# A change to a kernel

A Trainium2 kernel in Tile for eight cores. Each change is traced through the code before it is run; then its result is given, and at the end why.

## The inputs

From the reference program:

~~~python
kernel_name = 'mk_early_fusion_d1_tok_img256_r4_fdeaf4'
~~~

The reference program's inputs, by name, type and shape, before any split over the cores:

~~~text
x: bfloat16 [8, 64, 128, 64]
txt: bfloat16 [8, 32, 64]
L0_tok_W: bfloat16 [64, 1152]
L0_attn_w_qkv: bfloat16 [192, 64]
L0_attn_w_proj: bfloat16 [64, 64]
L0_attn_b_proj: bfloat16 [64]
L0_ffn_gate_w: bfloat16 [64, 8]
L0_ffn_gate_b: bfloat16 [8]
L0_ffn_W1: bfloat16 [8, 64, 128]
L0_ffn_b1: bfloat16 [8, 128]
L0_ffn_W2: bfloat16 [8, 128, 64]
L0_ffn_b2: bfloat16 [8, 64]
~~~

## The kernel

This version passes the check below. Lines that stand in the diff are not repeated here, as marked.

~~~python
import numpy as np
import concourse.bass as bass
import concourse.tile as tile
from concourse import mybir
F32 = mybir.dt.float32
F16 = mybir.dt.float16
BF16 = mybir.dt.bfloat16
I32 = mybir.dt.int32
# ... lines 9 to 14 stand in the diff
def kernel(tc, ins, outs):
    nc = tc.nc
    x, txt = ins["x"], ins["txt"]
    out = outs[0]
    p = np.arange(16)[None, :]
# ... lines 20 to 98 stand in the diff
        h_sb = cp.tile([128, 9, 64], F32, name="h_sb")
        h1 = cp.tile([128, 9, 64], F32, name="h1")
        obs = {
            0: cp.tile([128, 5, 64], BF16, name="ob0"),
            2: cp.tile([128, 2, 64], BF16, name="ob2"),
# ... lines 104 to 120 stand in the diff
                    nc.vector.tensor_copy(dst, src)
                else:
                    nc.scalar.copy(dst, src)
# ... lines 124 to 179 stand in the diff
            nc.tensor.matmul(qk_t[:, 32:64], lhsT=wk2, rhs=tcols, start=True, stop=True)
            for h in range(4):
                r = slice(32 * h, 32 * h + 32)
# ... lines 183 to 281 stand in the diff
            nc.vector.reciprocal(rc[0:P, 0:4 * n], ov[:, :, 16])
            on = wk.tile([128, 4, 64], F16, name=f"on{c}", tag="on")
# ... lines 284 to 303 stand in the diff
            z = wk.tile([128, 4, 8], F32, name=f"z{c}", tag="z")
# ... lines 305 to 310 stand in the diff
            nc.vector.tensor_scalar(dn[0:P, 0:n], th[0:P, 0:n], -1.0, 1.0, op0=ALU.mult, op1=ALU.add)
            nc.vector.reciprocal(dn[0:P, 0:n], dn[0:P, 0:n])
            nc.vector.scalar_tensor_tensor(th[0:P, 0:n], th[0:P, 0:n], 1.0, dn[0:P, 0:n], op0=ALU.add, op1=ALU.mult)
            sm = wk.tile([128, 4], F32, name=f"sm{c}", tag="sm")
            nc.vector.tensor_reduce(sm[0:P, 0:n], th[0:P, 0:n], axis=AX.X, op=ALU.add)
            nc.vector.reciprocal(sm[0:P, 0:n], sm[0:P, 0:n])
            nc.vector.tensor_tensor(th[0:P, 0:n], th[0:P, 0:n], mk[0:P, 0:n], op=ALU.mult)
# ... lines 318 to 360 stand in the diff
            F = 320 if c == 0 else 64 * n
            every = cp.tile([128, 8, F], BF16, name=f"every{c}")
            with tc.collective(replica_groups=[list(range(8))], shared_outs=[every[:]], sems=1) as cc:
                (recv,) = cc.sems
                inc = cc.remote_dma_broadcast_einops(every[:], obs[c][:].rearrange("p t d -> p (t d)"), remote_sem=recv, repeat="R p f -> S p R f")
                cc.wait_inc(recv, inc, acquire=[every[:]])
            for q in range(n // 2):
                for a in range(2):
# ... lines 369 to 409 stand in the diff
~~~

## The check

Each version is built for the chip and then run in the instruction-level simulator with its race detector on. The run must end, and the outputs must be finite and agree with the reference within bounds. A version can fail by a data race, a semaphore race, a deadlock, NaN or inf, wrong values, a read of memory that it has not written, or a refusal by the build. The simulator fills memory that was never written with NaN and refuses most reads of bytes that still belong to an earlier tile. Tile gives a tile its slot at its first write; tiles of one tag take their slots in the order in which the code first writes them, while other ready work may be reordered; a deadlock over slots is found when the kernel is built.

## Change 1, to the kernel above

~~~diff
--- before.py
+++ after.py
@@ -9,6 +9,8 @@
 ALU = mybir.AluOpType
 ACTF = mybir.ActivationFunctionType
 AX = mybir.AxisListType
+ENG = mybir.EngineType
+SAFE = (74.0 / 64.0) ** 2
 def input_shard_spec():
     m = ("core_a", "core_b", "hbm")
     return {"x": (m, None, None, None), "txt": (m, None, None)}
@@ -20,79 +22,93 @@
     f = np.arange(9)[:, None]
     ang = 2 * np.pi * f * p / 16
     dft_np = np.concatenate([np.cos(ang) / 4, -np.sin(ang) / 4], 0).astype(np.float16)
-    const_np = np.zeros((128, 272), np.float16)
-    const_np[0:64, 144:208] = const_np[0:64, 208:272] = np.eye(64) - 1.0 / 64
+    const_np = np.zeros((128, 324), np.float16)
     const_np[:, 0:128] = np.eye(128)
-    const_np[0:18, 128:144] = dft_np
+    const_np[0:64, 128:192] = const_np[0:64, 192:256] = np.eye(64) - 1.0 / 64
+    const_np[0:64, 256:320] = np.kron(np.eye(4), np.ones((16, 16)))
+    const_np[0:64, 320:324] = np.kron(np.eye(4), np.ones((16, 1)))
+    c_dft = nc.inline_tensor(dft_np, name="c_dft")
     c_const = nc.inline_tensor(const_np, name="c_const")
     with (
         tc.sbuf_pool(name="const", bufs=1) as cp,
         tc.sbuf_pool(name="work", bufs=2) as wk,
-        tc.sbuf_pool(name="pp", bufs=5) as ppool,
+        tc.sbuf_pool(name="pp", bufs=4) as ppool,
         tc.psum_pool(name="ps", bufs=2) as ps,
         tc.psum_pool(name="pm", bufs=3) as pm,
         tc.psum_pool(name="po", bufs=1) as po,
+        tc.manual_schedule(engines={ENG.PE, ENG.Activation, ENG.DVE, ENG.SP}),
     ):
+        eps = cp.tile([128, 1], F32, name="eps")
+        nc.vector.memset(eps[:], 1e-5)
+        warm = cp.tile([128, 1], F32, name="warm")
+        nc.scalar.activation(warm[:], eps[:], ACTF.Sqrt)
+        dft = cp.tile([18, 16], F16, name="dft")
+        nc.sync.dma_start(out=dft[:], in_=c_dft[:, :])
         wf = cp.tile([18, 64, 64], BF16, name="wf")
         nc.sync.dma_start(out=wf[:], in_=ins["L0_tok_W"][:, :].rearrange("d (r c) -> r d c", r=18))
-        cst = cp.tile([128, 272], F16, name="cst")
-        nc.scalar.dma_start(out=cst[:], in_=c_const[:, :])
+        cst = cp.tile([128, 324], F16, name="cst")
+        nc.gpsimd.dma_start(out=cst[:], in_=c_const[:, :])
         ident = cst[:, 0:128]
-        dft = cst[0:18, 128:144]
-        cen = cst[0:64, 144:272]
+        cen = cst[0:64, 128:256]
+        hmask = cst[0:64, 256:320]
+        hsel = cst[0:64, 320:324]
+        wqkv = cp.tile([64, 3, 64], BF16, name="wqkv")
+        nc.gpsimd.dma_start(out=wqkv[:], in_=ins["L0_attn_w_qkv"][:, :].rearrange("(s r) c -> r s c", s=3))
+        tx = cp.tile([32, 64], BF16, name="tx")
+        nc.gpsimd.dma_start(out=tx[:], in_=txt[0])
         xs = cp.tile([128, 17, 4, 64], BF16, name="xs")
         xv = x[0].rearrange("c (n h j) v -> h c n (j v)", n=16, h=2, j=4)
         xsf = xs[:].rearrange("p n j v -> p n (j v)")
         for lo, hi in ((0, 5), (5, 9), (9, 16)):
             for h in range(2):
-                eng = nc.sync if h == 0 else nc.scalar
-                eng.dma_start(out=xsf[64 * h:64 * h + 64, lo:hi], in_=xv[h][:, lo:hi])
-        wqkv = cp.tile([64, 3, 64], BF16, name="wqkv")
-        nc.gpsimd.dma_start(out=wqkv[:], in_=ins["L0_attn_w_qkv"][:, :].rearrange("(s r) c -> r s c", s=3))
-        tx = cp.tile([32, 64], BF16, name="tx")
-        nc.gpsimd.dma_start(out=tx[:], in_=txt[0])
+                nc.sync.dma_start(out=xsf[64 * h:64 * h + 64, lo:hi], in_=xv[h][:, lo:hi])
+        w1r = cp.tile([64, 1024], BF16, name="w1r")
+        b1r = cp.tile([1, 1024], BF16, name="b1r")
+        nc.sync.dma_start(out=w1r[:].rearrange("k (e m) -> k e m", e=8), in_=ins["L0_ffn_W1"][:, :, :].rearrange("e k m -> k e m"))
+        nc.sync.dma_start(out=b1r[:].rearrange("k (e m) -> k e m", e=8), in_=ins["L0_ffn_b1"][:, :].unsqueeze(0))
         wpn = cp.tile([64, 64], BF16, name="wpn")
         nc.sync.dma_start(out=wpn[:], in_=ins["L0_attn_w_proj"][:, :])
         wpa = cp.tile([65, 64], BF16, name="wpa")
         nc.sync.dma_start(out=wpa[64:65, :], in_=ins["L0_attn_b_proj"][:].unsqueeze(0))
-        w1r = cp.tile([64, 1032], BF16, name="w1r")
-        b1r = cp.tile([1, 1032], BF16, name="b1r")
-        nc.gpsimd.dma_start(out=w1r[:, 0:1024].rearrange("k (e m) -> k e m", e=8), in_=ins["L0_ffn_W1"][:, :, :].rearrange("e k m -> k e m"))
-        nc.sync.dma_start(out=w1r[:, 1024:1032], in_=ins["L0_ffn_gate_w"][:, :])
-        nc.sync.dma_start(out=b1r[:, 0:1024].rearrange("k (e m) -> k e m", e=8), in_=ins["L0_ffn_b1"][:, :].unsqueeze(0))
-        nc.sync.dma_start(out=b1r[:, 1024:1032], in_=ins["L0_ffn_gate_b"][:].unsqueeze(0))
+        gwa = cp.tile([65, 8], BF16, name="gwa")
+        nc.sync.dma_start(out=gwa[0:64, :], in_=ins["L0_ffn_gate_w"][:, :])
+        nc.sync.dma_start(out=gwa[64:65, :], in_=ins["L0_ffn_gate_b"][:].unsqueeze(0))
         w2 = cp.tile([128, 8, 64], BF16, name="w2")
         nc.sync.dma_start(out=w2[:], in_=ins["L0_ffn_W2"][:, :, :].rearrange("e k m -> k e m"))
         b2 = cp.tile([8, 64], BF16, name="b2")
         nc.sync.dma_start(out=b2[:], in_=ins["L0_ffn_b2"][:, :])
-        eps = cp.tile([128, 1], F32, name="eps")
-        nc.vector.memset(eps[:], 1e-5)
-        warm = cp.tile([128, 1], F32, name="warm")
-        nc.scalar.activation(warm[:], eps[:], ACTF.Sqrt)
-        on64 = cp.tile([1, 128], BF16, name="on64")
-        nc.gpsimd.memset(on64[:], 1.0 / 64)
         wqT = cp.tile([64, 4, 32], BF16, name="wqT")
         wkT = cp.tile([64, 4, 32], BF16, name="wkT")
-        wvT = cp.tile([64, 64], BF16, name="wvT")
         nc.vector.memset(wqT[:], 0.0)
         nc.vector.memset(wkT[:], 0.0)
-        va = cp.tile([128, 8, 4, 17], F16, name="va")
-        nc.gpsimd.memset(va[:, :, :, 16:17], 1.0)
         vbd = cp.tile([128, 4, 17], F16, name="vbd")
         nc.vector.memset(vbd[:], 0.0)
         kbd = cp.tile([128, 4, 32], BF16, name="kbd")
         nc.vector.memset(kbd[:], 0.0)
         qbd = cp.tile([128, 4, 32], BF16, name="qbd")
         nc.vector.memset(qbd[:], 0.0)
+        nmx = cp.tile([128, 1056], BF16, name="nmx")
+        nc.vector.memset(nmx[:], 0.0)
+        kone = cp.tile([128, 1], F32, name="kone")
+        nc.vector.memset(kone[:], 0.0)
+        for h in range(4):
+            nc.vector.memset(kone[32 * h:32 * h + 1, :], 1.0)
+        on64 = cp.tile([1, 128], BF16, name="on64")
+        nc.gpsimd.memset(on64[:], 1.0 / 64)
+        va = cp.tile([128, 8, 4, 17], F16, name="va")
+        nc.gpsimd.memset(va[:, :, :, 16:17], 1.0)
         for h in range(4):
             nc.gpsimd.memset(vbd[32 * h:32 * h + 32, h, 16:17], 1.0)
-        identb = cp.tile([128, 128], BF16, name="identb")
-        nc.vector.tensor_copy(identb[:], ident)
+        wvT = cp.tile([64, 64], BF16, name="wvT")
+        for h in range(2):
+            nc.gpsimd.tensor_copy(xs[64 * h:64 * h + 64, 16], xs[64:128, 15, 3:4, :].to_broadcast([64, 4, 64]))
         oT = cp.tile([65, 1056], F16, name="oT")
         nc.gpsimd.memset(oT[64:65, :], 1.0)
+        x2g = cp.tile([65, 1056], F16, name="x2g")
+        nc.gpsimd.memset(x2g[64:65, :], 1.0)
+        identb = cp.tile([128, 128], BF16, name="identb")
         x2T = cp.tile([128, 1056], F16, name="x2T")
         w1c = cp.tile([128, 8, 128], F16, name="w1c")
-        gwc = cp.tile([64, 8], F16, name="gwc")
         hnT = cp.tile([64, 1056], F16, name="hnT")
         q_sb = cp.tile([128, 1024], BF16, name="q_sb")
         k_sb = cp.tile([128, 1024], BF16, name="k_sb")
@@ -104,17 +120,58 @@
             3: cp.tile([128, 2, 64], BF16, name="ob3"),
         }
         nc.gpsimd.memset(obs[0][:, 4, :], 0.0)
-        def misc(shape, dt, name, pool=None):
-            pool = pool or pm
-            return pool.tile(shape, dt, tag="s" if pool is ps else "m", name=name)
+        def misc(shape, dt, name):
+            return pm.tile(shape, dt, tag="m", name=name)
+        def stats(src, n, tag):
+            P = src.shape[0]
+            st = wk.tile([128, 4, 6], F32, name="st" + tag, tag="st")
+            mv = wk.tile([128, 4, 2], F32, name="mv" + tag, tag="mv", bufs=4)
+            for i in range(n):
+                nc.vector.bn_stats(st[:P, i, :], src[:, i, :])
+            for i in range(n):
+                nc.vector.bn_aggr(mv[:P, i, :], st[:P, i, :])
+            return mv
+        def rstd_act(mv, P, n, tag):
+            v = wk.tile([128, 4], F32, name="v" + tag, tag="v")
+            y = wk.tile([128, 4], F32, name="y" + tag, tag="y", bufs=4)
+            nc.scalar.activation(v[:P, :n], mv[:P, :n, 1], ACTF.Sqrt, bias=eps[:P])
+            nc.vector.reciprocal(y[:P, :n], v[:P, :n])
+            return y
+        def rstd_dve(mv, P, n, tag):
+            v = wk.tile([128, 4], F32, name="v" + tag, tag="v")
+            y = wk.tile([128, 4], F32, name="y" + tag, tag="y", bufs=4)
+            t = wk.tile([128, 4], F32, name="t" + tag, tag="t")
+            ti = wk.tile([128, 4], I32, name="ti" + tag, tag="ti")
+            nc.vector.tensor_scalar(v[:P, :n], mv[:P, :n, 1], 1e-5, None, op0=ALU.add)
+            nc.vector.tensor_scalar(ti[:P, :n], v[:P, :n].bitcast(I32), 1, None, op0=ALU.logical_shift_right)
+            nc.vector.tensor_scalar(y[:P, :n].bitcast(I32), ti[:P, :n], -1.0, float(0x5F3759DF), op0=ALU.mult, op1=ALU.add)
+            for _ in range(2):
+                nc.vector.tensor_tensor(t[:P, :n], y[:P, :n], y[:P, :n], op=ALU.mult)
+                nc.vector.scalar_tensor_tensor(t[:P, :n], t[:P, :n], -0.5, v[:P, :n], op0=ALU.mult, op1=ALU.mult)
+                nc.vector.scalar_tensor_tensor(y[:P, :n], t[:P, :n], 1.5, y[:P, :n], op0=ALU.add, op1=ALU.mult)
+            return y
+        def apply(src, dst, mv, y, i0, n):
+            P = src.shape[0]
+            for i in range(n):
+                d, sr = dst[:, i], src[:, i, :]
+                if len(d.shape) == 3:
+                    sr = sr.unsqueeze(1).to_broadcast([P, 2, 64])
+                nc.vector.tensor_scalar(d, sr, mv[:P, i0 + i, 0:1], y[:P, i0 + i:i0 + i + 1], op0=ALU.subtract, op1=ALU.mult)
+        def transposes(src, n, tag):
+            P = src.shape[0]
+            tp = misc([64, 512], F16, "tp" + tag)
+            for i in range(n):
+                nc.tensor.transpose(tp[:, i * P:(i + 1) * P], src[:, i, :], ident[0:P, 0:P])
+            return tp
         M = cp.tile([128, 2, 4, 64], F16, name="M")
         mp = misc([128, 32, 16], F32, "mp")
         for dd in range(32):
-            nc.tensor.matmul(mp[:, dd, :], lhsT=wf[:, 2 * dd:2 * dd + 2, :].rearrange("r a c -> r (a c)"), rhs=dft, start=True, stop=True)
+            nc.tensor.matmul(mp[:, dd, :], lhsT=wf[:, 2 * dd:2 * dd + 2, :].rearrange("r a c -> r (a c)"), rhs=dft[:], start=True, stop=True)
         mpv = mp[:].rearrange("p d (b h j) -> p h d b j", b=2, h=2, j=4)
-        Mv = M[:].rearrange("p b j (d t) -> p t d b j", t=2)
-        for d2 in range(2):
-            for h in range(2):
+        Mv = M[:].rearrange("p b j (d t) -> p t h d b j" if False else "p b j (d t) -> p t d b j", t=2)
+        nc.vector.tensor_copy(identb[:], ident)
+        for h in range(2):
+            for d2 in range(2):
                 src = mpv[64 * d2:64 * d2 + 64, h]
                 dst = Mv[64 * h:64 * h + 64, d2]
                 if d2 == 0:
@@ -124,56 +181,124 @@
         wt = misc([64, 4, 64], BF16, "wt")
         for s in range(3):
             nc.tensor.transpose(wt[:, s, :], wqkv[:, s, :], identb[0:64, 0:64])
-        nc.tensor.transpose(wt[:, 3, :], wpn[:], identb[0:64, 0:64])
         nc.vector.tensor_scalar(wqT[:, :, 1:17], wt[:, 0, :].rearrange("p (h d) -> p h d", h=4), 0.25, None, op0=ALU.mult)
         nc.vector.tensor_copy(wkT[:, :, 1:17], wt[:, 1, :].rearrange("p (h d) -> p h d", h=4))
-        nc.vector.tensor_copy(wvT[:], wt[:, 2, :])
-        nc.vector.tensor_copy(wpa[0:64, :], wt[:, 3, :])
-        def layernorm(src, dst, n, tag, act):
-            P = src.shape[0]
-            st = wk.tile([128, 4, 6], F32, name="st" + tag, tag="st")
-            mv = wk.tile([128, 4, 2], F32, name="mv" + tag, tag="mv")
-            for i in range(n):
-                nc.vector.bn_stats(st[:P, i, :], src[:, i, :])
-            for i in range(n):
-                nc.vector.bn_aggr(mv[:P, i, :], st[:P, i, :])
-            v = wk.tile([128, 4], F32, name="v" + tag, tag="v")
-            y = wk.tile([128, 4], F32, name="y" + tag, tag="y")
-            if act:
-                nc.scalar.activation(v[:P, :n], mv[:P, :n, 1], ACTF.Sqrt, bias=eps[:P])
-                nc.vector.reciprocal(y[:P, :n], v[:P, :n])
-                if tag == "f1":
-                    nc.scalar.activation(warm[:], v[:, 0:1], ACTF.Exp)
-            else:
-                t = wk.tile([128, 4], F32, name="t" + tag, tag="t")
-                ti = wk.tile([128, 4], I32, name="ti" + tag, tag="ti")
-                nc.vector.tensor_scalar(v[:P, :n], mv[:P, :n, 1], 1e-5, None, op0=ALU.add)
-                nc.vector.tensor_scalar(ti[:P, :n], v[:P, :n].bitcast(I32), 1, None, op0=ALU.logical_shift_right)
-                nc.vector.tensor_scalar(y[:P, :n].bitcast(I32), ti[:P, :n], -1.0, float(0x5F3759DF), op0=ALU.mult, op1=ALU.add)
-                for _ in range(2):
-                    nc.vector.tensor_tensor(t[:P, :n], y[:P, :n], y[:P, :n], op=ALU.mult)
-                    nc.vector.scalar_tensor_tensor(t[:P, :n], t[:P, :n], -0.5, v[:P, :n], op0=ALU.mult, op1=ALU.mult)
-                    nc.vector.scalar_tensor_tensor(y[:P, :n], t[:P, :n], 1.5, y[:P, :n], op0=ALU.add, op1=ALU.mult)
-            for i in range(n):
-                d, sr = dst[:, i], src[:, i, :]
-                if len(d.shape) == 3:
-                    sr = sr.unsqueeze(1).to_broadcast([P, 2, 64])
-                nc.vector.tensor_scalar(d, sr, mv[:P, i, 0:1], y[:P, i:i + 1], op0=ALU.subtract, op1=ALU.mult)
-        def transpose_to(dstT, c0, src, n, tag, pool=None):
-            P = src.shape[0]
-            tp = misc([64, 512], F16, "tp" + tag, pool)
-            for i in range(n):
-                nc.tensor.transpose(tp[:, i * P:(i + 1) * P], src[:, i, :], ident[0:P, 0:P])
-            nc.vector.tensor_copy(dstT[0:64, c0:c0 + n * P], tp[:, 0:n * P])
         wq2 = wqT[:].rearrange("p h d -> p (h d)")
         wk2 = wkT[:].rearrange("p h d -> p (h d)")
+        gr = misc([64, 2, 64], F32, "gr")
+        for i, w in enumerate((wqT, wkT)):
+            wd = cp.tile([64, 64], BF16, name=f"wd{i}")
+            nc.gpsimd.tensor_copy(wd[:].rearrange("p (h d) -> p h d", h=4), w[:, :, 1:17])
+            nc.tensor.matmul(gr[:, i, :], lhsT=wd[:], rhs=wd[:], start=True, stop=True)
+        nc.vector.tensor_copy(wvT[:], wt[:, 2, :])
+        nc.vector.tensor_copy(h_sb[0:32, 8, :], tx[:])
+        mvt = stats(h_sb[0:32, 8:9, :], 1, "t")
+        yt = rstd_act(mvt, 32, 1, "t")
+        hnt = wk.tile([32, 1, 64], F16, name="hnt", tag="hnt")
+        def tokens(c, hp, i0):
+            for t in range(2):
+                for a in range(2):
+                    k = 0
+                    for b in range(2):
+                        for j in range(4):
+                            nc.tensor.matmul(hp[64 * a:64 * a + 64, i0 + t, :], lhsT=xs[:, 4 * c + 2 * a + t + b, j, :], rhs=M[:, b, j, :], start=(k == 0), stop=(k == 7))
+                            k += 1
+        hp01 = misc([128, 4, 64], F32, "hp01")
+        tokens(0, hp01, 0)
+        tokens(1, hp01, 2)
+        gk = cp.tile([64, 64], F32, name="gk")
+        nc.vector.tensor_tensor(gk[:], gr[:, 1, :], hmask, op=ALU.mult)
+        nc.vector.tensor_tensor(gk[:], gr[:, 0, :], gk[:], op=ALU.mult)
+        rs = cp.tile([64, 1], F32, name="rs")
+        nc.vector.tensor_reduce(rs[:], gk[:], axis=AX.X, op=ALU.add)
+        hself = cp.tile([64, 4], F32, name="hself")
+        nc.gpsimd.tensor_copy(hself[:], hsel)
+        apply(h_sb[0:32, 8:9, :], hnt[:], mvt, yt, 0, 1)
+        fs = misc([1, 4], F32, "fs")
+        nc.tensor.matmul(fs[:], lhsT=rs[:], rhs=hself[:], start=True, stop=True)
+        fm = cp.tile([1, 1], F32, name="fm")
+        nc.vector.tensor_reduce(fm[:], fs[:], axis=AX.X, op=ALU.max)
+        flag = cp.tile([1, 1], I32, name="flag")
+        nc.vector.tensor_scalar(flag[:], fm[:], SAFE, None, op0=ALU.is_gt)
+        unsafe = nc.values_load(flag[0:1, 0:1], engines=(ENG.PE, ENG.DVE), min_val=0, max_val=1)
+        mv01 = stats(hp01[:], 4, "f01")
+        nc.scalar.copy(h_sb[:, 0:4, :], hp01[:])
+        y01 = rstd_act(mv01, 128, 4, "f01")
+        nc.scalar.activation(warm[:], eps[:], ACTF.Exp)
+        hn01 = wk.tile([128, 4, 64], F16, name="hn01", tag="hn")
+        apply(hp01[:], hn01[:], mv01, y01, 0, 4)
+        we = ps.tile([128, 2, 512], F32, tag="s", name="we")
+        for j in range(2):
+            nc.tensor.matmul(we[:, j, :], lhsT=cen, rhs=w1r[:, 512 * j:512 * j + 512], start=True, stop=False)
+            nc.tensor.matmul(we[:, j, :], lhsT=on64[:], rhs=b1r[:, 512 * j:512 * j + 512], start=False, stop=True)
+        nc.scalar.copy(w1c[:].rearrange("p e m -> p (e m)"), we[:].rearrange("p j m -> p (j m)"))
+        tpt = transposes(hnt[:], 1, "t")
+        nc.vector.tensor_copy(hnT[:, 1024:1056], tpt[:, 0:32])
+        def row_maxima():
+            hnB = cp.tile([64, 1056], F16, name="hnB")
+            qB = cp.tile([128, 1056], BF16, name="qB")
+            kB = cp.tile([128, 1056], BF16, name="kB")
+            hc = cp.tile([128, 2, 64], F32, name="hcB")
+            hb = cp.tile([128, 2, 64], F16, name="hbB")
+            for c in range(4):
+                hp = misc([128, 2, 64], F32, f"hpB{c}")
+                tokens(c, hp, 0)
+                nc.vector.tensor_copy(hc[:], hp[:])
+                mv = stats(hc[:], 2, f"B{c}")
+                y = rstd_dve(mv, 128, 2, f"B{c}")
+                apply(hc[:], hb[:], mv, y, 0, 2)
+                tp = transposes(hb[:], 2, f"B{c}")
+                nc.vector.tensor_copy(hnB[:, 256 * c:256 * c + 256], tp[:, 0:256])
+            nc.vector.tensor_copy(hnB[:, 1024:1056], hnT[:, 1024:1056])
+            for lo in (0, 352, 704):
+                qk = ps.tile([128, 2, 512], F32, tag="s", name=f"qkB{lo}")
+                nc.tensor.matmul(qk[:, 0, 0:352], lhsT=wq2, rhs=hnB[:, lo:lo + 352], start=True, stop=True)
+                nc.tensor.matmul(qk[:, 1, 0:352], lhsT=wk2, rhs=hnB[:, lo:lo + 352], start=True, stop=True)
+                nc.vector.tensor_copy(qB[:, lo:lo + 352], qk[:, 0, 0:352])
+                nc.vector.tensor_copy(kB[:, lo:lo + 352], qk[:, 1, 0:352])
+            nm = cp.tile([128, 4, 32], BF16, name="nmB")
+            nc.vector.memset(nm[:], 0.0)
+            ma = cp.tile([128, 2], F32, name="maB")
+            for t in range(9):
+                P = 32 if t == 8 else 128
+                for h in range(4):
+                    r = slice(32 * h, 32 * h + 32)
+                    lq = qB[r, 128 * t:128 * t + P]
+                    s = ps.tile([128, 2, 512], F32, tag="s", name=f"sB{t}_{h}")
+                    for j in range(2):
+                        nc.tensor.matmul(s[0:P, j, :], lhsT=lq, rhs=kB[r, 512 * j:512 * j + 512], start=True, stop=True)
+                    s2 = misc([128, 32], F32, f"sxB{t}_{h}")
+                    nc.tensor.matmul(s2[0:P], lhsT=lq, rhs=kB[r, 1024:1056], start=True, stop=True)
+                    nc.vector.tensor_reduce(ma[0:P, 0:1], s[0:P].rearrange("p a b -> p (a b)"), axis=AX.X, op=ALU.max)
+                    nc.vector.tensor_reduce(ma[0:P, 1:2], s2[0:P], axis=AX.X, op=ALU.max)
+                    nc.vector.tensor_tensor(ma[0:P, 0:1], ma[0:P, 0:1], ma[0:P, 1:2], op=ALU.max)
+                    nc.vector.tensor_scalar(nm[0:P, h, 0:1], ma[0:P, 0:1], -1.0, None, op0=ALU.mult)
+                nt = misc([128, 128], BF16, f"ntB{t}")
+                nc.tensor.transpose(nt[:, 0:P], nm[0:P].rearrange("p h d -> p (h d)"), identb[0:P, 0:P])
+                nc.vector.tensor_copy(nmx[:, 128 * t:128 * t + P], nt[:, 0:P])
+        with tc.If(unsafe > 0):
+            row_maxima()
+        def front_T(c, hn):
+            tp = transposes(hn, 2, f"f{c}")
+            nc.vector.tensor_copy(hnT[:, 256 * c:256 * c + 256], tp[:, 0:256])
+        def front_qk(c, act):
+            cols = slice(256 * c, 256 * c + 256)
+            qk = misc([128, 2, 256], F32, f"qk{c}")
+            nc.tensor.matmul(qk[:, 0, :], lhsT=wq2, rhs=hnT[:, cols], start=True, stop=True)
+            nc.tensor.matmul(qk[:, 1, :], lhsT=wk2, rhs=hnT[:, cols], start=True, stop=True)
+            if act:
+                nc.scalar.activation(k_sb[:, cols], qk[:, 1, :], ACTF.Identity, bias=kone[:])
+            nc.vector.tensor_tensor(q_sb[:, cols], qk[:, 0, :], nmx[:, cols], op=ALU.add)
+            if not act:
+                nc.vector.tensor_scalar(k_sb[:, cols], qk[:, 1, :], kone[:], None, op0=ALU.add)
+        def front_v(c):
+            vp = misc([128, 2, 64], F32, f"vp{c}")
+            for t in range(2):
+                nc.tensor.matmul(vp[:, t, :], lhsT=hnT[:, 256 * c + 128 * t:256 * c + 128 * t + 128], rhs=wvT[:], start=True, stop=True)
+            nc.vector.tensor_copy(va[:, 2 * c:2 * c + 2, :, 0:16], vp[:].rearrange("p t (h d) -> p t h d", h=4))
         kbd2 = kbd[:].rearrange("p h d -> p (h d)")
         qbd2 = qbd[:].rearrange("p h d -> p (h d)")
         def front_text():
-            nc.vector.tensor_copy(h_sb[0:32, 8, :], tx[:])
-            hnt = wk.tile([32, 1, 64], F16, name="hnt", tag="hnt")
-            layernorm(h_sb[0:32, 8:9, :], hnt[:], 1, "t", True)
-            transpose_to(hnT, 1024, hnt[:], 1, "t")
             qk_t = misc([128, 128], F32, "qk_t")
             tcols = hnT[:, 1024:1056]
             nc.tensor.matmul(qk_t[:, 0:32], lhsT=wq2, rhs=tcols, start=True, stop=True)
@@ -183,99 +308,103 @@
                 nc.tensor.matmul(qk_t[r, 64:80], lhsT=tcols, rhs=wvT[:, 16 * h:16 * h + 16], start=True, stop=True)
             for h in range(4):
                 r = slice(32 * h, 32 * h + 32)
-                nc.vector.tensor_copy(qbd[r, h, :], qk_t[r, 0:32])
-                nc.vector.tensor_copy(kbd[r, h, :], qk_t[r, 32:64])
+                nc.vector.tensor_tensor(qbd[r, h, :], qk_t[r, 0:32], nmx[r, 1024:1056], op=ALU.add)
+                nc.vector.tensor_scalar(kbd[r, h, :], qk_t[r, 32:64], kone[r], None, op0=ALU.add)
                 nc.vector.tensor_copy(vbd[r, h, 0:16], qk_t[r, 64:80])
-        def front(c):
-            pool = pm
-            if c == 3:
-                for h in range(2):
-                    nc.gpsimd.tensor_copy(xs[64 * h:64 * h + 64, 16], xs[64:128, 15, 3:4, :].to_broadcast([64, 4, 64]))
-            hp = misc([128, 2, 64], F32, f"hp{c}", pool)
-            for t in range(2):
-                for a in range(2):
-                    k = 0
-                    for b in range(2):
-                        for j in range(4):
-                            nc.tensor.matmul(hp[64 * a:64 * a + 64, t, :], lhsT=xs[:, 4 * c + 2 * a + t + b, j, :], rhs=M[:, b, j, :], start=(k == 0), stop=(k == 7))
-                            k += 1
-            hc = h_sb[:, 2 * c:2 * c + 2, :]
-            if c < 2:
-                nc.scalar.copy(hc, hp[:])
-            else:
-                nc.vector.tensor_copy(hc, hp[:])
-            hn = wk.tile([128, 2, 64], F16, name=f"hn{c}", tag="hn")
-            layernorm(hc, hn[:], 2, f"f{c}", c < 2)
-            transpose_to(hnT, 256 * c, hn[:], 2, f"f{c}", pool)
-            cols = hnT[:, 256 * c:256 * c + 256]
-            qk = misc([128, 2, 256], F32, f"qk{c}", pool)
-            nc.tensor.matmul(qk[:, 0, :], lhsT=wq2, rhs=cols, start=True, stop=True)
-            nc.tensor.matmul(qk[:, 1, :], lhsT=wk2, rhs=cols, start=True, stop=True)
-            if c < 2:
-                nc.scalar.copy(q_sb[:, 256 * c:256 * c + 256], qk[:, 0, :])
-            else:
-                nc.vector.tensor_copy(q_sb[:, 256 * c:256 * c + 256], qk[:, 0, :])
-            nc.vector.tensor_copy(k_sb[:, 256 * c:256 * c + 256], qk[:, 1, :])
-            vp = misc([128, 2, 64], F32, f"vp{c}", pool)
-            for t in range(2):
-                nc.tensor.matmul(vp[:, t, :], lhsT=hnT[:, 256 * c + 128 * t:256 * c + 128 * t + 128], rhs=wvT[:], start=True, stop=True)
-            nc.vector.tensor_copy(va[:, 2 * c:2 * c + 2, :, 0:16], vp[:].rearrange("p t (h d) -> p t h d", h=4))
+            wp = misc([64, 64], BF16, "wp")
+            nc.tensor.transpose(wp[:], wpn[:], identb[0:64, 0:64])
+            nc.vector.tensor_copy(wpa[0:64, :], wp[:])
+        def gen_front23():
+            hp23 = misc([128, 4, 64], F32, "hp23")
+            tokens(2, hp23, 0)
+            nc.vector.tensor_copy(h_sb[:, 4:6, :], hp23[:, 0:2, :])
+            yield
+            tokens(3, hp23, 2)
+            nc.vector.tensor_copy(h_sb[:, 6:8, :], hp23[:, 2:4, :])
+            mv = stats(h_sb[:, 4:8, :], 4, "f23")
+            yield
+            y = rstd_dve(mv, 128, 4, "f23")
+            hn = wk.tile([128, 4, 64], F16, name="hn23", tag="hn")
+            apply(h_sb[:, 4:8, :], hn[:], mv, y, 0, 4)
+            yield
+            yield
+            yield
+            for c in (2, 3):
+                front_T(c, hn[:, 2 * c - 4:2 * c - 2, :])
+                yield
+                front_qk(c, False)
+                yield
+                front_v(c)
+                yield
+            front_text()
         T0 = {0: 0, 2: 4, 3: 6, 1: 8}
         NT = {0: 4, 2: 2, 3: 2, 1: 1}
         COL = {0: 0, 2: 512, 3: 768, 1: 1024}
         o_ps = {}
         started = set()
-        def o_of(c):
+        def av(c, idx, lhsT, rhs):
             if c not in o_ps:
                 o_ps[c] = po.tile([128, 4, 4, 17], F32, tag="o", name=f"o{c}")
-            return o_ps[c]
-        def av(c, dst, lhsT, rhs):
-            nc.tensor.matmul(dst, lhsT=lhsT, rhs=rhs, start=c not in started, stop=False, skip_group_check=True)
+            nc.tensor.matmul(o_ps[c][idx], lhsT=lhsT, rhs=rhs, start=c not in started, stop=False, skip_group_check=True)
             started.add(c)
-        def attn(c, qt, nq, kts):
-            w = 128 * nq
-            for hp in range(2):
-                s = ps.tile([128, 2, 512], F32, tag="s", name=f"s{c}_{qt}_{kts[0]}_{hp}")
+        class Unit:
+            def __init__(self, c, qt, nq, kts, hp):
+                self.a = (c, qt, nq, kts, hp)
+            def S(self):
+                c, qt, nq, kts, hp = self.a
+                w = 128 * nq
+                self.s = ps.tile([128, 2, 512], F32, tag="s", name=f"s{c}_{qt}_{kts[0]}_{hp}")
                 for j in range(2):
                     r = slice(64 * hp + 32 * j, 64 * hp + 32 * j + 32)
                     for ki, kt in enumerate(kts):
-                        nc.tensor.matmul(s[:, j, w * ki:w * ki + w], lhsT=k_sb[r, 128 * kt:128 * kt + 128], rhs=q_sb[r, 128 * qt:128 * qt + w], start=True, stop=True)
-                pt = ppool.tile([128, 2, 512], BF16, tag="pt", name=f"p{c}_{qt}_{kts[0]}_{hp}")
-                nc.scalar.activation(pt[:], s[:], ACTF.Exp)
-                o = o_of(c)
+                        nc.tensor.matmul(self.s[:, j, w * ki:w * ki + w], lhsT=k_sb[r, 128 * kt:128 * kt + 128], rhs=q_sb[r, 128 * qt:128 * qt + w], start=True, stop=True)
+            def E(self):
+                c, qt, nq, kts, hp = self.a
+                self.p = ppool.tile([128, 2, 512], BF16, tag="pt", name=f"p{c}_{qt}_{kts[0]}_{hp}")
+                nc.scalar.activation(self.p[:], self.s[:], ACTF.Exp)
+            def AV(self):
+                c, qt, nq, kts, hp = self.a
+                w = 128 * nq
                 for j in range(2):
                     h = 2 * hp + j
                     for ki, kt in enumerate(kts):
                         for t in range(nq):
-                            av(c, o[:, qt + t - T0[c], h, :], pt[:, j, w * ki + 128 * t:w * ki + 128 * t + 128], va[:, kt, h, :])
-        def attn_txtkeys(c):
-            w = 128 * NT[c]
-            s = ps.tile([128, 512], F32, tag="s", name=f"sx{c}")
-            nc.tensor.matmul(s[:, 0:w], lhsT=kbd2, rhs=q_sb[:, COL[c]:COL[c] + w], start=True, stop=True)
-            pt = ppool.tile([128, 512], BF16, tag="pt", name=f"px{c}")
-            nc.scalar.activation(pt[:, 0:w], s[:, 0:w], ACTF.Exp)
-            for t in range(NT[c]):
-                av(c, o_of(c)[:, t, :, :], pt[:, 128 * t:128 * t + 128], vbd[:])
-        def attn_txtq():
-            c = 1
-            o = o_of(c)
-            s = ps.tile([128, 8, 128], F32, tag="s", name="st")
-            for kt in range(8):
-                nc.tensor.matmul(s[:, kt, :], lhsT=k_sb[:, 128 * kt:128 * kt + 128], rhs=qbd2, start=True, stop=True)
-            pt = ppool.tile([128, 8, 128], BF16, tag="pt", name="ptx")
-            nc.scalar.activation(pt[:], s[:], ACTF.Exp)
-            s2 = ps.tile([128, 128], F32, tag="s", name="stt")
-            nc.tensor.matmul(s2[:], lhsT=kbd2, rhs=qbd2, start=True, stop=True)
-            pt2 = ppool.tile([128, 128], BF16, tag="pt", name="ptt")
-            nc.scalar.activation(pt2[:], s2[:], ACTF.Exp)
-            for h in range(4):
+                            av(c, np.s_[:, qt + t - T0[c], h, :], self.p[:, j, w * ki + 128 * t:w * ki + 128 * t + 128], va[:, kt, h, :])
+        class TextKeys:
+            def __init__(self, c):
+                self.c = c
+            def S(self):
+                c = self.c
+                w = 128 * NT[c]
+                self.s = ps.tile([128, 512], F32, tag="s", name=f"sx{c}")
+                nc.tensor.matmul(self.s[:, 0:w], lhsT=kbd2, rhs=q_sb[:, COL[c]:COL[c] + w], start=True, stop=True)
+            def E(self):
+                w = 128 * NT[self.c]
+                self.p = ppool.tile([128, 512], BF16, tag="pt", name=f"px{self.c}")
+                nc.scalar.activation(self.p[:, 0:w], self.s[:, 0:w], ACTF.Exp)
+            def AV(self):
+                for t in range(NT[self.c]):
+                    av(self.c, np.s_[:, t, :, :], self.p[:, 128 * t:128 * t + 128], vbd[:])
+        class TextQueries:
+            def S(self):
+                self.s = ps.tile([128, 8, 128], F32, tag="s", name="st")
                 for kt in range(8):
-                    av(c, o[0:32, 0, h, :], pt[:, kt, 32 * h:32 * h + 32], va[:, kt, h, :])
-                av(c, o[0:32, 0, h, :], pt2[:, 32 * h:32 * h + 32], vbd[:, h, :])
-        cws, cwTs = {}, {}
+                    nc.tensor.matmul(self.s[:, kt, :], lhsT=k_sb[:, 128 * kt:128 * kt + 128], rhs=qbd2, start=True, stop=True)
+                self.s2 = misc([128, 128], F32, "stt")
+                nc.tensor.matmul(self.s2[:], lhsT=kbd2, rhs=qbd2, start=True, stop=True)
+            def E(self):
+                self.p = ppool.tile([128, 8, 128], BF16, tag="pt", name="ptx")
+                nc.scalar.activation(self.p[:], self.s[:], ACTF.Exp)
+                self.p2 = ppool.tile([128, 128], BF16, tag="ptt", name="ptt", bufs=1)
+                nc.scalar.activation(self.p2[:], self.s2[:], ACTF.Exp)
+            def AV(self):
+                for h in range(4):
+                    for kt in range(8):
+                        av(1, np.s_[0:32, 0, h, :], self.p[:, kt, 32 * h:32 * h + 32], va[:, kt, h, :])
+                    av(1, np.s_[0:32, 0, h, :], self.p2[:, 32 * h:32 * h + 32], vbd[:, h, :])
+        cws = {}
         def post(c):
             n, P, t0, col = NT[c], (32 if c == 1 else 128), T0[c], COL[c]
-            last = c == 3
             o = o_ps[c]
             rc = wk.tile([128, 16], F32, name=f"rc{c}", tag="rc")
             ov = o[0:P, 0:n].rearrange("p t h d -> p (t h) d")
@@ -284,20 +413,31 @@
             nc.vector.tensor_tensor(
                 on[0:P, 0:n].rearrange("p t (h d) -> p (t h) d", h=4), ov[:, :, 0:16],
                 rc[0:P, 0:4 * n].unsqueeze(2).to_broadcast([P, 4 * n, 16]), op=ALU.mult)
-            transpose_to(oT, col, on[0:P, 0:n], n, f"o{c}")
+            yield
+            tp = transposes(on[0:P, 0:n], n, f"o{c}")
+            nc.vector.tensor_copy(oT[0:64, col:col + n * P], tp[:, 0:n * P])
+            yield
             pj = misc([128, 4, 64], F32, f"pj{c}")
             for t in range(n):
                 nc.tensor.matmul(pj[0:P, t, :], lhsT=oT[:, col + P * t:col + P * t + P], rhs=wpa[:], start=True, stop=True)
-            nc.vector.tensor_tensor(h1[0:P, t0:t0 + n, :], pj[0:P, 0:n, :], h_sb[0:P, t0:t0 + n, :], op=ALU.add)
+            h1c = h1[0:P, t0:t0 + n, :]
+            nc.vector.tensor_tensor(h1c, pj[0:P, 0:n, :], h_sb[0:P, t0:t0 + n, :], op=ALU.add)
+            mv = stats(h1c, n, f"p{c}")
+            yield
+            y = rstd_dve(mv, P, n, f"p{c}")
+            yield
             xn = wk.tile([128, 4, 2, 64], F16, name=f"xn{c}", tag="xn")
-            layernorm(h1[0:P, t0:t0 + n, :], xn[0:P, 0:n], n, f"p{c}", False)
+            apply(h1c, xn[0:P, 0:n], mv, y, 0, n)
+            yield
             tx2 = misc([128, 512], F16, f"tx{c}")
             for i in range(n):
                 nc.tensor.transpose(tx2[:, i * P:(i + 1) * P], xn[0:P, i].rearrange("p a d -> p (a d)"), ident[0:P, 0:P])
             nc.vector.tensor_scalar(x2T[:, col:col + n * P], tx2[:, 0:n * P], 1.0, None, op0=ALU.add)
+            nc.vector.tensor_copy(x2g[0:64, col:col + n * P], tx2[0:64, 0:n * P])
+            yield
             g = misc([128, 4, 8], F32, f"g{c}")
             for t in range(n):
-                nc.tensor.matmul(g[0:P, t, :], lhsT=x2T[0:64, col + P * t:col + P * t + P], rhs=gwc[:], start=True, stop=True)
+                nc.tensor.matmul(g[0:P, t, :], lhsT=x2g[:, col + P * t:col + P * t + P], rhs=gwa[:], start=True, stop=True)
             m8 = wk.tile([128, 4, 8], F32, name=f"m8{c}", tag="m8")
             for t in range(n):
                 nc.vector.max(m8[0:P, t, :], g[0:P, t, :])
@@ -305,6 +445,7 @@
             nc.vector.tensor_tensor(z[0:P, 0:n], g[0:P, 0:n], m8[0:P, 0:n, 0:1].to_broadcast([P, n, 8]), op=ALU.subtract)
             mk = wk.tile([128, 4, 8], F32, name=f"mk{c}", tag="mk")
             nc.vector.tensor_tensor(mk[0:P, 0:n], g[0:P, 0:n], m8[0:P, 0:n, 1:2].to_broadcast([P, n, 8]), op=ALU.is_ge)
+            yield
             th = wk.tile([128, 4, 8], F32, name=f"th{c}", tag="th")
             nc.scalar.activation(th[0:P, 0:n], z[0:P, 0:n], ACTF.Tanh, scale=0.5)
             dn = wk.tile([128, 4, 8], F32, name=f"dn{c}", tag="dn")
@@ -318,43 +459,48 @@
             cw = cp.tile([128, 4, 8], F16, name=f"cw{c}")
             nc.vector.tensor_tensor(cw[0:P, 0:n], th[0:P, 0:n], sm[0:P, 0:n].unsqueeze(2).to_broadcast([P, n, 8]), op=ALU.mult)
             cws[c] = cw
+            yield
             ct = misc([8, 512], F16, f"ct{c}")
             for t in range(n):
                 nc.tensor.transpose(ct[:, P * t:P * t + P], cw[0:P, t, :], ident[0:P, 0:P])
-            cwT = cp.tile([8, 512], F16, name=f"cwT{c}")
+            cwT = wk.tile([8, 512], F16, name=f"cwT{c}", tag="cwT")
             nc.vector.tensor_copy(cwT[:, 0:n * P], ct[:, 0:n * P])
-            cwTs[c] = cwT
-        def expert_weights():
-            we = ps.tile([128, 2, 512], F32, tag="s", name="we")
-            for j in range(2):
-                nc.tensor.matmul(we[:, j, :], lhsT=cen, rhs=w1r[:, 512 * j:512 * j + 512], start=True, stop=False)
-                nc.tensor.matmul(we[:, j, :], lhsT=on64[:], rhs=b1r[:, 512 * j:512 * j + 512], start=False, stop=True)
-            wg = misc([128, 8], F32, "wg")
-            nc.tensor.matmul(wg[:], lhsT=cen, rhs=w1r[:, 1024:1032], start=True, stop=False)
-            nc.tensor.matmul(wg[:], lhsT=on64[:], rhs=b1r[:, 1024:1032], start=False, stop=True)
-            w1f = w1c[:].rearrange("p e m -> p (e m)")
-            nc.vector.tensor_copy(w1f, we[:].rearrange("p j m -> p (j m)"))
-            nc.vector.tensor_copy(gwc[:], wg[0:64, :])
-        def moe(c, t):
-            P, t0, col = (32 if c == 1 else 128), T0[c], COL[c]
-            cols = slice(col + P * t, col + P * t + P)
-            s = ps.tile([128, 2, 4, 128], F32, tag="s", name=f"m{c}_{t}")
-            for e in range(8):
-                j = e % 2
-                nc.tensor.matmul(s[:, j, e // 2, 0:P], lhsT=w1c[64 * j:64 * j + 64, e, :], rhs=x2T[64 * j:64 * j + 64, cols], start=True, stop=True)
-            hid = wk.tile([128, 2, 4, 128], BF16, name=f"hid{c}_{t}", tag="hid", bufs=3)
-            nc.scalar.activation(hid[:, :, :, 0:P], s[:, :, :, 0:P], ACTF.Gelu)
-            y = misc([128, 8, 64], F32, f"y{c}_{t}")
-            for e in range(8):
-                nc.tensor.matmul(y[0:P, e, :], lhsT=hid[:, e % 2, e // 2, 0:P], rhs=w2[:, e, :], start=True, stop=True)
-            ys = wk.tile([128, 8, 64], BF16, name=f"ys{c}_{t}", tag="ys", bufs=3)
-            nc.vector.tensor_tensor(ys[0:P], y[0:P], cws[c][0:P, t, :].unsqueeze(2).to_broadcast([P, 8, 64]), op=ALU.mult)
-            acc = misc([128, 64], F32, f"acc{c}_{t}")
-            nc.tensor.matmul(acc[0:P], lhsT=cwTs[c][:, P * t:P * t + P], rhs=b2[:], start=True, stop=False)
-            for e in range(8):
-                nc.tensor.matmul(acc[0:P], lhsT=identb[0:P, 0:P], rhs=ys[0:P, e, :], start=False, stop=(e == 7))
-            ob = obs[0][0:P, 4, :] if c == 1 else obs[c][:, t, :]
-            nc.vector.tensor_tensor(ob, acc[0:P], h1[0:P, t0 + t, :], op=ALU.add)
+            yield
+            bb = misc([128, 4, 64], F32, f"bb{c}")
+            for t in range(n):
+                nc.tensor.matmul(bb[0:P, t, :], lhsT=cwT[:, P * t:P * t + P], rhs=b2[:], start=True, stop=True)
+            nc.vector.tensor_tensor(h1c, bb[0:P, 0:n, :], h1c, op=ALU.add)
+        class Moe:
+            def __init__(self, c, t):
+                self.c, self.t, self.P, self.n = c, t, (32 if c == 1 else 128), f"{c}_{t}"
+            def up(self):
+                P, c0 = self.P, COL[self.c] + self.P * self.t
+                self.s = ps.tile([128, 2, 4, 128], F32, tag="s", name="m" + self.n)
+                for e in range(8):
+                    j = e % 2
+                    nc.tensor.matmul(self.s[:, j, e // 2, 0:P], lhsT=w1c[64 * j:64 * j + 64, e, :], rhs=x2T[64 * j:64 * j + 64, c0:c0 + P], start=True, stop=True)
+            def gelu(self):
+                P = self.P
+                self.hid = wk.tile([128, 2, 4, 128], BF16, name="hid" + self.n, tag="hid", bufs=5)
+                nc.scalar.activation(self.hid[:, :, :, 0:P], self.s[:, :, :, 0:P], ACTF.Gelu)
+            def down(self):
+                P = self.P
+                self.y = misc([128, 8, 64], F32, "y" + self.n)
+                for e in range(8):
+                    nc.tensor.matmul(self.y[0:P, e, :], lhsT=self.hid[:, e % 2, e // 2, 0:P], rhs=w2[:, e, :], start=True, stop=True)
+            def scale(self):
+                P = self.P
+                self.ys = wk.tile([128, 8, 64], BF16, name="ys" + self.n, tag="ys", bufs=3)
+                nc.vector.tensor_tensor(self.ys[0:P], self.y[0:P], cws[self.c][0:P, self.t, :].unsqueeze(2).to_broadcast([P, 8, 64]), op=ALU.mult)
+            def acc(self):
+                P = self.P
+                self.a = misc([128, 64], F32, "acc" + self.n)
+                for e in range(8):
+                    nc.tensor.matmul(self.a[0:P], lhsT=identb[0:P, 0:P], rhs=self.ys[0:P, e, :], start=(e == 0), stop=(e == 7))
+            def fin(self):
+                P, c, t = self.P, self.c, self.t
+                ob = obs[0][0:P, 4, :] if c == 1 else obs[c][:, t, :]
+                nc.vector.tensor_tensor(ob, self.a[0:P], h1[0:P, T0[c] + t, :], op=ALU.add)
         ovr = out[:, 0:1024, :].rearrange("r (v q a t) d -> q a v r (t d)", v=64, q=4, a=2, t=2)
         def ship(c):
             n = NT[c]
@@ -369,41 +515,89 @@
                     nc.sync.dma_start(out=ovr[T0[c] // 2 + q][a], in_=every[64 * a:64 * a + 64, :, 128 * q:128 * q + 128])
             if c == 0:
                 nc.sync.dma_start(out=out[:, 1024:1056, :].rearrange("r p d -> p r d"), in_=every[0:32, :, 256:320])
-        front_text()
-        front(0)
-        front(1)
-        expert_weights()
-        attn(0, 0, 2, (0, 1))
-        attn(0, 2, 2, (0, 1))
-        front(2)
-        attn(0, 0, 4, (2,))
-        attn(0, 0, 4, (3,))
-        attn_txtkeys(0)
-        front(3)
-        attn(0, 0, 4, (4,))
-        attn(0, 0, 4, (5,))
-        attn(0, 0, 4, (6,))
-        attn(0, 0, 4, (7,))
-        attn_txtq()
-        attn(2, 4, 2, (0, 1))
-        post(0)
-        post(1)
+        units = []
+        for kts in ((0, 1),):
+            units += [Unit(0, 0, 2, kts, 0), Unit(0, 0, 2, kts, 1), Unit(0, 2, 2, kts, 0), Unit(0, 2, 2, kts, 1)]
+        for kt in range(2, 8):
+            units += [Unit(0, 0, 4, (kt,), 0), Unit(0, 0, 4, (kt,), 1)]
+        units += [TextKeys(0)]
+        e0 = len(units)
+        units += [Unit(2, 4, 2, (0, 1), 0), Unit(2, 4, 2, (0, 1), 1), TextKeys(2)]
         for k in range(2, 8, 2):
-            attn(2, 4, 2, (k, k + 1))
-        attn_txtkeys(2)
-        attn(3, 6, 2, (0, 1))
-        post(2)
+            units += [Unit(2, 4, 2, (k, k + 1), 0), Unit(2, 4, 2, (k, k + 1), 1)]
+        e2 = len(units)
+        units += [TextQueries()]
+        e1 = len(units)
+        units += [Unit(3, 6, 2, (0, 1), 0), Unit(3, 6, 2, (0, 1), 1), TextKeys(3)]
         for k in range(2, 8, 2):
-            attn(3, 6, 2, (k, k + 1))
-        attn_txtkeys(3)
-        post(3)
-        for t in range(4):
-            moe(0, t)
-        moe(1, 0)
-        ship(0)
-        moe(2, 0)
-        moe(2, 1)
+            units += [Unit(3, 6, 2, (k, k + 1), 0), Unit(3, 6, 2, (k, k + 1), 1)]
+        front_T(0, hn01[:, 0:2, :])
+        front_T(1, hn01[:, 2:4, :])
+        front_qk(0, True)
+        units[0].S()
+        front_qk(1, False)
+        units[0].E()
+        units[1].S()
+        units[1].E()
+        front_v(0)
+        front_v(1)
+        units[0].AV()
+        units[2].S()
+        fill = [gen_front23()]
+        nu = len(units)
+        for u in range(2, nu):
+            if u + 1 < nu:
+                units[u + 1].S()
+            units[u].E()
+            units[u - 1].AV()
+            if u == e0:
+                fill.append(post(0))
+            if u == e2:
+                fill.append(post(2))
+            if u == e1:
+                fill.append(post(1))
+            for g in list(fill):
+                if next(g, StopIteration) is StopIteration:
+                    fill.remove(g)
+        A = [Moe(1, 0)] + [Moe(0, t) for t in range(4)] + [Moe(2, 0), Moe(2, 1)]
+        B = [Moe(3, 0), Moe(3, 1)]
+        A[0].up()
+        units[-1].AV()
+        A[1].up()
+        while fill:
+            for g in list(fill):
+                if next(g, StopIteration) is StopIteration:
+                    fill.remove(g)
+        p3 = post(3)
+        next(p3)
+        all_ = A + B
+        na = len(A)
+        for i in range(na):
+            A[i].gelu()
+            if i < 7:
+                next(p3)
+            A[i].down()
+            if i + 2 < na + 2:
+                all_[i + 2].up()
+            A[i].scale()
+            if i > 0:
+                A[i - 1].acc()
+                A[i - 1].fin()
+            if i == 5:
+                ship(0)
+        A[-1].acc()
+        A[-1].fin()
         ship(2)
-        moe(3, 0)
-        moe(3, 1)
+        for m in B:
+            m.gelu()
+        for _ in p3:
+            pass
+        B[0].down()
+        B[0].scale()
+        B[1].down()
+        B[1].scale()
+        B[0].acc()
+        B[0].fin()
+        B[1].acc()
+        B[1].fin()
         ship(3)
~~~

### Trace

1. The diff, hunk by hunk.
 - Header: adds `ENG` and `SAFE`.
 - Setup: a wider `cst` with `hmask` and `hsel`; `pp` drops to 4 buffers; `tc.manual_schedule` covers PE, Activation, DVE and SP. New tiles are `nmx`, `kone`, `gwa`, `x2g` and others.
 - Helpers: `layernorm` splits into `stats`, `rstd_*` and `apply`. The Gram test `gr`/`gk`/`fs`/`flag` drives `tc.If(unsafe > 0)` around `row_maxima()`.
 - Front: `front_T`, `front_qk`, `front_v`, and a generator `gen_front23` for chunks 2 and 3.
 - Attention: classes with `S`, `E`, `AV` over tags "s" (2 slots), "pt" (4) and "o" (1).
 - `post` becomes a generator; `Moe` splits into stages.
 - Tail: a software-pipelined loop over `units`, with the generators advanced from `fill`.

2. PSUM size. Tag "s" is 2 x 512 x 4 = 4096 bytes, two banks, times 2 slots = 4 banks. "m" has 3 one-bank slots. "o" is 4*4*17*4 = 1088 bytes, one bank. The total is 8 banks, the size the Trainium skill's PSUM page gives. It fits exactly.

3. Early "m" tiles: mp, wt, gr, hp01, fs, tpt. Does hp01, which reuses mp's slot, wait for something later? It needs mp's copies into `M`, and these stand earlier. fs takes wt's slot, whose last read, `wvT`, is earlier on DVE. tpt takes gr's slot, after `gk`. The rotation is free.

4. New operands. `gk` takes one PSUM input per instruction. The `fs` matmul is K=64, F32 on both sides, output [1,4]. `hself` is written by GpSimd from SBUF `cst`, without touching PSUM. `gwa` rows 0:64 and 64 come from two DMAs; `x2g` row 64 from a memset. `nmx` is zeroed whole before the conditional, so the untaken branch leaves zeros. These are legal and written before use.

5. Does the accumulator "o" block? post(0) is appended at u == e0 and its first segment, with both reads of `ov`, runs in that trip. o2's first matmul is AV(units[e0]), at u = e0+1. The same spacing holds for e2 to o1 and e1 to o3. No cycle arises.

6. "s" slots. At trip u, `units[u + 1].S()` needs the slot of units[u-1], whose `E()` was issued a trip earlier. In the MoE tail, `all_[i + 2].up()` follows `A[i].gelu()`. The largest index is 6+2 = 8 of 9 entries. This closes.

7. `B[0].up()` runs at i=5 and needs chunk 3 of `x2T`. p3 has had 1 + 6 = 7 nexts by then, and `x2T` is written in segment 6. Closed by the count.

8. Does `gen_front23` produce chunks 2 and 3 before the units that read them? The unit indices: 0 to 3 hold kts (0,1); kt=2 is 4 and 5; kt=3 is 6 and 7; kt=4 is 8 and 9; kt=5 is 10 and 11; kt=6 is 12 and 13; kt=7 is 14 and 15; TextKeys(0) is 16. So e0 = 17.

9. The generator's segments: (1) tokens(2); (2) tokens(3) and stats; (3) rstd and apply; (4) and (5) are bare `yield`s; (6) `front_T(2)`; (7) `front_qk(2)`; (8) `front_v(2)`; (9) `front_T(3)`; (10) `front_qk(3)`; (11) `front_v(3)`; (12) `front_text()`. The loop starts at u=2 and calls `next` once per trip, after `units[u + 1].S()`, `units[u].E()` and `units[u - 1].AV()`. Segment k therefore runs at the end of trip u = k+1.

10. First trip, u=2: S(3), E(2), AV(1), then segment 1. All of this uses chunks 0 and 1, already written by `front_qk(0, True)`, `front_qk(1, False)`, `front_v(0)` and `front_v(1)`.

11. Middle trip, u=7: `units[8].S()` is issued first. It is Unit(0, 0, 4, (4,), 0), with lhsT `k_sb[r, 128 * kt:128 * kt + 128]` = `k_sb[r, 512:640]`. Who has written those columns? `front_qk(c)` writes 256c to 256c+256; c=0 and c=1 cover 0 to 511. Columns 512 to 767 come from `front_qk(2, False)`, segment 7, at the end of trip u=8. At u=7 the generator runs only segment 6.

12. Could anything else have filled them? `k_sb = cp.tile([128, 1024], BF16, name="k_sb")` has no memset among the printed lines, and `row_maxima` writes `kB`, not `k_sb`. The pool has one buffer per name, and no earlier writer of these columns stands under that name. Tile tracks dependences in the order of the code, so the later write becomes a write after this read and cannot be drawn in front of it; PE is also under the manual order. units[9].S(), at u=8, also precedes segment 7.

13. Other places of the same kind. AV(8) at u=9 reads `va[:, 4, h, :]`, while `front_v(2)` is segment 8, at the end of u=9; columns 0:16 are unwritten at the read. units[12].S() (kt=6) at u=11 precedes `front_qk(3)`, segment 10, at the end of u=11. AV(12) at u=13 comes after `front_v(3)` at u=12, and `front_text` at u=13 precedes TextKeys(0).S() at u=15. So several reads fall short by one or two trips.

14. What do they return? The score matmul multiplies never-written `k_sb` bytes, which the simulator fills with NaN. The scores of unit 8 are NaN, `Exp` writes NaN into its `pt`, and AV adds it into o0 for every query tile of chunk 0. No data race results, because the later write is ordered after the read. No slot refusal is evident: `k_sb` already has its slot, and no earlier tile is shown owning those bytes.

15. Weighing. Pools, slots and indices of the tail close, and no build refusal was found. The read in step 11 occurs on every schedule, since program order fixes it. Its origin is a read before the write; what surfaces is the NaN fill reaching matmul, exponential and outputs. The forecast is NaN, with an unwritten-read report as the close alternative.

Verdict before the run: it produces NaN or inf (chance of passing: 4 in 100).

### Result

The version read memory that it had not written, or went out of bounds.

~~~text
concourse.bass_interp.WorkerFailure: Worker process crashed during simulation: 1 (exit code 1), 2 (exit code 1), 3 (exit code 1), 4 (exit code 1), 5 (exit code 1), 6 (exit code 1), 7 (exit code 1), 8 (exit code 1)
Worker 1 raised RuntimeError: Attempt to read data for sbuf tensor k_sb_188 (id: 38) accessed memory that's uninitialized
(The other workers' errors are in this exception's `raised`, and on stderr.)
~~~

## Trying a fix

Steps 8 to 13 found it. The message's `k_sb_188` (id: 38) is the `k_sb` of step 11, read before `front_qk(2, False)`. Segment 7 must reach trip u=6; dropping the two bare `yield`s of segments 4 and 5 supplies that and also serves `va` and chunk 3.

~~~diff
--- before.py
+++ after.py
@@ -328,6 +328,4 @@
             apply(h_sb[:, 4:8, :], hn[:], mv, y, 0, 4)
             yield
-            yield
-            yield
             for c in (2, 3):
                 front_T(c, hn[:, 2 * c - 4:2 * c - 2, :])
~~~

`front_qk(2)` now runs at the end of u=6, before units[8].S() at u=7; `front_v(2)` at u=7, before AV(8) at u=9; `front_qk(3)` at u=9, before units[12].S() at u=11; `front_text` at u=11. No tile or slot is added, and each "m" tile is still read within its segment. The remaining risk is a second fault in `post`, the MoE tail or the numerics that the stop at `k_sb` hid. Chance of passing: 82 in 100.

The patched version passed the check.

The patched version passed, so emitting both chunks two segments earlier is enough; it was not run on a chip. This cures the fault. It gives up the two trips left empty between `apply` and `front_T(2)`. Two `next` calls before the loop are another place, untested. The forecast's "each "m" tile is still read within its segment" is too simple: `hp23` spans segments 1 and 2, though each half of it is read in the segment that writes it.

## Why change 1 failed

The deciding rule comes from the code: a generator segment is emitted only when `next` reaches it, and a dependence follows emission order, so a later write can only wait behind the read. The earlier kernel called `front(2)` and `front(3)` before `attn(0, 0, 4, (4,))`, which protected these lines.

A chip would be harmed: the scores would come from leftover SBUF bytes (not run).

The trace in hindsight. The cause was right, though the predicted symptom was not. Steps 8 to 11 decided it.

Step 14 is false: "`Exp` writes NaN into its `pt`". The read of `k_sb` itself was refused as uninitialized, so no NaN reached an exponential. Step 15 repeats this: "what surfaces is the NaN fill".

Step 13's further faults are gone in the patched version: `front_v(2)` becomes segment 6, in trip 7, before `AV` of `units[8]` in trip 9, and `front_qk(3, False)` becomes segment 8, in trip 9, before trip 11.

The message settles step 12's doubt about an earlier writer of the `k_sb` bytes that were read.

To carry over. When straight-line production is turned into a generator advanced once per loop trip, number its segments, bare `yield` lines included, and compare the trip of each write with the trip of the earliest read, prefetched ones included, here `units[u + 1].S()`. Where the two trips are equal, compare their places in the trip.
